# A change to a kernel

A Trainium2 kernel in Tile. Each change is traced through the code before it is run; then its result is given, and at the end why.

## The inputs

From the reference program:

~~~python
kernel_name = 'mk_adaln_d1_jaxref_r4_48d38d'
~~~

The reference program's inputs, by name, type and shape:

~~~text
L0_attn_x: float32 [4, 1024, 256]
L0_attn_w_qkv: float32 [768, 256]
L0_attn_b_qkv: float32 [768]
L0_attn_w_o: float32 [256, 256]
L0_attn_b_o: float32 [256]
L0_ffn_gate_weight: float32 [32, 256]
L0_ffn_e_score_correction_bias: float32 [32]
L0_ffn_experts_gate_up: float32 [32, 256, 256]
L0_ffn_experts_down: float32 [32, 256, 128]
L0_ffn_shared_gate_w: float32 [256, 256]
L0_ffn_shared_up_w: float32 [256, 256]
L0_ffn_shared_down_w: float32 [256, 256]
L0_c: float32 [4, 256]
L0_wmod: float32 [256, 1536]
~~~

## The kernel

This version passes the check below. Parts that the changes do not touch are left out, as marked.

~~~python
from contextlib import ExitStack
import concourse.bass as bass
import concourse.tile as tile
from concourse import mybir
from concourse.masks import make_identity
from concourse._compat import with_exitstack
F32 = mybir.dt.float32
I32 = mybir.dt.int32
AF = mybir.ActivationFunctionType
ALU = mybir.AluOpType
AX = mybir.AxisListType
P = 128
B, S, D = 4, 1024, 256
H, HD = 16, 16
NG = H // 4
VD = HD + 1
VW = H * VD + 15
VW += VW % 2
NT = B * S // P
TB = S // P
KK = D // P
E, I, TOP_K, N_GROUP, TOPK_GROUP = 32, 128, 6, 8, 4
GS = E // N_GROUP
GROUPS = ((0, 1, 2), (3,))
ROUTE_SCALE = 2.5
EPS = 1e-5
ROWS = [len(bs) * S * TOP_K for bs in GROUPS]
SURE = -(-(ROWS[0] - E * (P - 1)) // P) // 4 * 4
MOST = ROWS[0] // P
TAIL = sum(ROWS) // P
SUM = TAIL + E
XW = D + 16
ASIDE = (SUM + 1) * P
LOWEST = -3.0e38
TAKEN = 3.0e38
# ... lines 36 to 57 left out
):
    nc = tc.nc
    const = ctx.enter_context(tc.tile_pool(name="const", bufs=1))
    psum = ExitStack()
    ps1 = psum.enter_context(tc.tile_pool(name="ps1", bufs=7, space=bass.MemoryType.PSUM))
    ps2 = psum.enter_context(tc.tile_pool(name="ps2", bufs=1, space=bass.MemoryType.PSUM))
    def bank(name):
        return ps1.tile([P, 512], F32, tag="bank", name=name)
    x_sb = const.tile([P, NT, D], F32, name="x_sb")
    x_v = x.rearrange("(t p) d -> p t d", p=P)
    out_v = out.rearrange("(t p) d -> p t d", p=P)
    nc.sync.dma_start(out=x_sb[:, 0:TB, :], in_=x_v[:, 0:TB, :])
    ident = const.tile([P, P], F32, name="ident")
    make_identity(nc, ident)
    nhalf = const.tile([P, TB], F32, name="nhalf")
    nc.gpsimd.memset(nhalf, -0.5)
    sa = const.tile([P, KK, B], F32, name="sa")
    ca1 = const.tile([P, KK, B], F32, name="ca1")
    dram = ctx.enter_context(tc.tile_pool(name="dram", bufs=2, space=bass.MemoryType.DRAM))
    mod_rows = dram.tile([B, 4, D], F32, name="mod_rows", bufs=1)
    def run(*steps):
        steps = list(steps)
        while steps:
            for s in list(steps):
                if next(s, s) is s:
                    steps.remove(s)
    def chain(*parts):
        for p in parts:
            yield from p
    lnp = ctx.enter_context(tc.tile_pool(name="lnp", bufs=2))
    fr1 = ctx.enter_context(tc.tile_pool(name="fr1", bufs=1))
    fr2 = ctx.enter_context(tc.tile_pool(name="fr2", bufs=2))
    fr3 = ctx.enter_context(tc.tile_pool(name="fr3", bufs=3))
    fr4 = ctx.enter_context(tc.tile_pool(name="fr4", bufs=B))
    proj = ExitStack()
    prp = proj.enter_context(tc.tile_pool(name="prp", bufs=1, side="right"))
    wq_sb = prp.tile([P, KK, D], F32, name="wq_sb")
    wk_sb = prp.tile([P, KK, D], F32, name="wk_sb")
    wv_sb = prp.tile([P, KK, VW], F32, name="wv_sb")
    bq_sb = prp.tile([P, KK], F32, name="bq_sb")
    bk_sb = prp.tile([P, KK], F32, name="bk_sb")
    bv_sb = prp.tile([P, VW], F32, name="bv_sb")
    attn = ExitStack()
    ap3 = attn.enter_context(tc.tile_pool(name="ap3", bufs=3))
    wp = attn.enter_context(tc.tile_pool(name="wp", bufs=1))
    vp = attn.enter_context(tc.tile_pool(name="vp", bufs=2))
    with tc.tile_pool(name="setup", bufs=1) as sp:
        cT_sb = sp.tile([P, KK, B], F32, name="cT_sb")
        wmod_sb = sp.tile([P, KK, 6 * D], F32, name="wmod_sb")
# ... lines 107 to 113 left out
        for b in range(1, B):
            nc.sync.dma_start(
                out=x_sb[:, b * TB : (b + 1) * TB, :], in_=x_v[:, b * TB : (b + 1) * TB, :]
            )
        sc = sp.tile([P, KK, B], F32, name="sc")
# ... lines 119 to 135 left out
        rows = sp.tile([B, 4, D], F32, name="rows")
# ... lines 137 to 148 left out
        for part in (0, 3):
            row = rows[:, part, :]
            sgn = sp.tile([B, D], F32, name=f"sgn_{part}", tag="sgn")
            nc.vector.tensor_scalar(sgn, row, 0.0, 2.0, ALU.is_ge, ALU.mult)
            neg = sp.tile([B, D], F32, name=f"neg_{part}", tag="neg")
            nc.vector.tensor_scalar(neg, row, -1.0, 0.25, ALU.mult, ALU.max)
            nc.vector.tensor_max(row, row, neg)
            nc.vector.scalar_tensor_tensor(row, sgn, -1.0, row, ALU.add, ALU.mult)
        nc.sync.dma_start(out=mod_rows[:, :, :], in_=rows)
    def statistics_steps(t0, n, name, res):
        st = lnp.tile([P, TB, 6], F32, name=f"st_{name}_{t0}", tag="st")
        mv = lnp.tile([P, TB, 2], F32, name=f"mv_{name}_{t0}", tag="mv")
# ... lines 161 to 165 left out
        ve = lnp.tile([P, TB], F32, name=f"ve_{name}_{t0}", tag="ve")
        rstd = lnp.tile([P, TB], F32, name=f"rstd_{name}_{t0}", tag="rstd")
# ... lines 168 to 170 left out
    def layernorm_T(b, scale1, shift, dst):
# ... lines 172 to 175 left out
        for half in range(2):
            xn = fr2.tile([P, 4, D], F32, name=f"xn_{b}_{half}", tag="turn")
# ... lines 178 to 196 left out
    gate_sb = fr1.tile([P, KK, E], F32, name="gate_sb")
    eb_sb = fr1.tile([P, E], F32, name="eb_sb")
    nc.scalar.dma_start(out=gate_sb, in_=gateT)
    nc.scalar.dma_start(out=eb_sb, in_=ebias.partition_broadcast(P))
    ones = fr1.tile([P, P], F32, name="ones")
    nc.gpsimd.memset(ones, 1.0)
    before = fr1.tile([P, P], F32, name="before")
    nc.gpsimd.affine_select(
        before, ones, pattern=[[1, P]], compare_op=ALU.is_gt, fill=0.0, base=0,
        channel_multiplier=-1,
    )
    upto = fr1.tile([P, P], F32, name="upto")
# ... lines 209 to 212 left out
    going = fr1.tile([P, E * TB], F32, name="going")
    nc.gpsimd.memset(going, 1.0)
    nc.gpsimd.memset(going.rearrange("p (e t) -> p e t", t=TB)[:, :, 0:1], 0.0)
    thresholds = fr1.tile([E, NT], F32, name="thresholds")
    own = fr1.tile([P, SUM], F32, name="own")
    tails = fr1.tile([P, E], F32, name="tails")
    slots = fr1.tile([P, TOP_K], F32, name="slots")
    sources = fr1.tile([P, NT], F32, name="sources")
# ... lines 221 to 233 left out
    xd = dram.tile([SUM * P, XW], F32, name="xd", bufs=1)
    yd = dram.tile([ASIDE + sum(ROWS), D], F32, name="yd", bufs=1)
    paces, copies = [], []
    def after(instruction, names):
        for name in names:
            tc.add_manual_dep(
                instruction.ins, name,
                mybir.DependencyInfo(mybir.DependencyClass.Sync, mybir.DependencyReason.DATA),
                reason="order",
            )
    def clear_steps():
        zero = prp.tile([P, XW], F32, name="zero")
        nc.gpsimd.memset(zero, 0.0)
        rows = xd[SURE * P :, :].rearrange("(n r p) d -> n p r d", p=P, r=8)
        for i in range((SUM - SURE) // 8):
            clear = nc.scalar.dma_start(
                out=rows[i], in_=zero.unsqueeze(1).to_broadcast([P, 8, XW])
            )
            after(clear, paces[-1:])
            yield
    h2s, h2ds, chosens, combs, ranks, carries, counts, bases, placed = ({} for _ in range(9))
    places, weights, numbers, scatters, backs = ({} for _ in range(5))
    def temp(b, slot, a, c):
        t = fr1.tile([P, TB * (E + 8)], F32, name=f"temp_{b}_{slot}", tag=f"temp{slot}")
        return t[:, : a * c].rearrange("p (a c) -> p a c", c=c)
    def small(name, *shape, dtype=F32):
        return fr1.tile(list(shape), dtype, name=name, tag=name.split("_", 1)[0])
    def front_steps(b):
        mods = small(f"mods_{b}", P, 2, D)
        nc.sync.dma_start(out=mods, in_=mod_rows[b, 1:3, :].partition_broadcast(P))
        res = []
        h2d = h2ds[b] = dram.tile([S, D], F32, name=f"h2d_{b}", bufs=1)
        logits = temp(b, 0, TB, E)
        eng = nc.gpsimd if b + 1 < B else nc.vector
        for half in range(2):
# ... lines 269 to 278 left out
            if b == B - 1 and half == 0:
                rows = fr2.tile([P, 4, XW], F32, name=f"rows_{b}", tag="turn")
            else:
                if b not in h2s:
                    h2s[b] = fr2.tile([P, TB, XW], F32, name=f"h2_{b}", tag="h2")
                if b == B - 1:
                    nc.sync.dma_start(
                        out=h2s[b][:, :4, :D],
                        in_=h2d[: 4 * P, :].rearrange("(t p) d -> p t d", p=P),
                    )
                rows = h2s[b][:, t0 : t0 + 4, :]
            for t in range(4):
                h = rows[:, t, :D]
                x_t = x_sb[:, b * TB + t0 + t, :]
                if b == B - 1:
                    nc.scalar.activation(
                        h, x_t, AF.Identity, scale=rstd[:, t : t + 1], bias=shift[:, t : t + 1]
                    )
                else:
# ... lines 298 to 303 left out
            for _ in range(2):
                yield
            nc.sync.dma_start(out=tokens, in_=rows[:, :, :D])
            h2T = fr2.tile([P, KK, 512], F32, name=f"h2T_{b}_{half}", tag="turn")
            for kk in range(KK):
# ... lines 309 to 315 left out
            for i in range(0, 4, 2):
# ... lines 317 to 328 left out
                yield
        score = temp(b, 1, TB, E)
        nc.scalar.activation(score, logits, AF.Sigmoid)
        yield
        sfc = temp(b, 2, TB, E)
        nc.vector.tensor_add(sfc, score, eb_sb.unsqueeze(1).to_broadcast([P, TB, E]))
        gsc = small(f"gsc_{b}", P, TB, N_GROUP + 4)
# ... lines 336 to 352 left out
        nc.vector.tensor_scalar(gmask, grep[:, :, :N_GROUP], TAKEN, None, ALU.is_ge)
        msc = temp(b, 3, TB, E + 8)
        nc.gpsimd.memset(msc, LOWEST)
        mm = temp(b, 0, TB, E)
        nc.vector.tensor_mul(
            mm.rearrange("p t (g s) -> p t g s", s=GS),
# ... lines 359 to 368 left out
        nc.vector.memset(m8[:, :, TOP_K:], LOWEST)
        mrep = temp(b, 2, TB, E + 8)
        for t in range(TB):
            nc.vector.match_replace(mrep[:, t, :], m8[:, t, :], msc[:, t, :], TAKEN)
            if t % 4 == 3:
                yield
        chosen = chosens[b] = fr3.tile([P, E, TB], F32, name=f"chosen_{b}", tag="chosen")
        chosen_t = chosen.rearrange("p e t -> p t e")
        nc.vector.tensor_scalar(chosen_t, mrep[:, :, :E], TAKEN, None, ALU.is_ge)
        comb = combs[b] = fr3.tile([P, TB, E], F32, name=f"comb_{b}", tag="comb")
# ... lines 379 to 387 left out
        yield
        flat = chosen.rearrange("p e t -> p (e t)")
        sums = temp(b, 1, E, TB)
        nc.vector.tensor_tensor_scan(
            sums.rearrange("p e t -> p (e t)"), going, flat, 0.0, ALU.mult, ALU.add
        )
        earlier = temp(b, 2, 1, E * TB)[:, 0, :]
        nc.vector.tensor_sub(earlier, sums.rearrange("p e t -> p (e t)"), flat)
        yield
        pr = bank(f"pr_{b}")
        nc.tensor.matmul(pr[:, : E * TB], ones, earlier, start=True, stop=False)
        nc.tensor.matmul(pr[:, : E * TB], before, flat, start=False, stop=True)
        first = b == 0
        rank = ranks[b] = fr3.tile([P, E, TB], F32, name=f"rank_{b}", tag="rank")
# ... lines 402 to 414 left out
        carry = carries[b] = fr3.tile([P, E], F32, name=f"carry_{b}", tag="carry")
        count = counts[b] = fr3.tile([E, 1], F32, name=f"count_{b}", tag="count")
# ... lines 417 to 423 left out
    def count_blocks(gi, rows, n):
        above = small(f"above_{gi}", E, NT)[:, :n]
        nc.vector.tensor_scalar(above, thresholds[:, :n], rows, None, ALU.is_lt)
        need = fr1.tile([E, P], F32, name="need") if gi == 0 else temp(B, 2, 1, P)[:E, 0, :]
        nc.vector.tensor_reduce(need[:, 0:1], above, AX.X, ALU.add)
        nc.vector.tensor_scalar(need, ones[:E, :], need[:, 0:1], None, ALU.mult)
        return need
    needs, ends, bounds, deltas = [], [], [], []
    def base_steps(gi):
        rows = small(f"rows_{gi}", E, 2)
# ... lines 434 to 438 left out
        need = count_blocks(gi, rows[:, 0:1], (NT - TB, TB)[gi])
        needs.append(need)
        yield
        pb = bank(f"pb_{gi}")
        parts = [(need, before, upto)] + [(n, ones, ones) for n in needs[:gi]]
        for i, (n, to_all, to_own) in enumerate(parts):
            first, last = i == 0, i == len(parts) - 1
            nc.tensor.matmul(pb[:, :E], n, to_all[:E, :E], start=first, stop=last)
        for i, (n, to_all, to_own) in enumerate(parts):
            first, last = i == 0, i == len(parts) - 1
            nc.tensor.matmul(
                pb[:E, E : E + 1], to_own[:E, :E], n[:, 0:1], start=first, stop=last
# ... lines 451 to 453 left out
        base, bound, delta = (
            fr1.tile([P, E], F32, name=f"{name}_{gi}") for name in ("base", "bound", "delta")
# ... lines 456 to 462 left out
        else:
# ... lines 464 to 466 left out
            nc.vector.tensor_sub(delta, delta, tails)
        bounds.append(bound)
        deltas.append(delta)
        end = fr1.tile([E, 1], F32, name=f"end_{gi}")
        nc.vector.tensor_scalar(end, pb[:E, E : E + 1], float(P), None, ALU.mult)
        ends.append(end)
        yield
        s0, s1 = ((0, SURE), (SURE, TAIL))[gi]
        pe = bank(f"pe_{gi}")
        for i, end in enumerate(ends):
            past = temp(B + gi, i, 1, s1 - s0)[:E, 0, :]
            nc.vector.tensor_scalar(past, own[:E, s0:s1], end, None, ALU.is_ge)
            nc.tensor.matmul(
# ... lines 480 to 482 left out
        number = numbers[gi] = fr1.tile([1, s1 - s0], I32, name=f"number_{gi}")
        whose = pe[0:1, : s1 - s0]
        if gi == 1:
            again, whose = (temp(B, i, 1, s1 - s0)[0:1, 0, :] for i in (2, 3))
            nc.vector.tensor_scalar(again, pe[0:1, : s1 - s0], float(E), float(E), ALU.is_ge, ALU.mult)
            nc.vector.tensor_sub(whose, pe[0:1, : s1 - s0], again)
        nc.vector.tensor_scalar(number, whose, float(E - 1), float(2 * I), ALU.min, ALU.mult)
        yield
    def place_step(gi, b):
        place, far = temp(b, 1, E, TB), temp(b, 3, E, TB)
        for_all = [t.unsqueeze(2).to_broadcast([P, E, TB]) for t in (bounds[gi], deltas[gi], bases[gi])]
        nc.vector.tensor_tensor(far, ranks[b], for_all[0], ALU.is_ge)
        nc.vector.tensor_mul(far, far, for_all[1])
        nc.vector.tensor_add(place, ranks[b], for_all[2])
        nc.vector.tensor_add(place, place, far)
        nc.vector.tensor_mul(place, place, chosens[b])
        return place
    def place_steps(gi, bs):
        for b in bs:
            place = place_step(gi, b)
            p8 = placed[b] = fr4.tile([P, TB, 8], F32, name=f"p8_{b}", tag="p8")
            yield
            for t in range(TB):
                nc.vector.max(p8[:, t, :], place[:, :, t])
                if t % 4 == 3:
                    yield
            pi = places[b] = fr4.tile([P, TB, 8], I32, name=f"pi_{b}", tag="pi")
            nc.vector.tensor_scalar(pi, p8, -1.0, 0.0, ALU.add, ALU.max)
    def weight_steps(gi, b):
        place = place_step(gi, b)
        wk = weights[b] = fr4.tile([P, TB, 8], F32, name=f"wk_{b}", tag="wk")
        yield
        for k in range(TOP_K):
            is_k = temp(b, 2, TB, E)
            nc.vector.tensor_tensor(
                is_k, place.rearrange("p e t -> p t e"),
                placed[b][:, :, k : k + 1].to_broadcast([P, TB, E]), ALU.is_equal,
            )
            nc.vector.tensor_mul(is_k, is_k, combs[b])
            nc.vector.tensor_reduce(wk[:, :, k], is_k, AX.X, ALU.add)
            yield
    def scatter_steps(gi):
        scatters[gi] = []
        order = GROUPS[gi][1:] + GROUPS[gi][:1]
        for n, b in enumerate(order):
# ... lines 528 to 532 left out
            for t in range(TB):
                if t == 4 and n == 1:
                    c = order[2]
                    h2s[c] = fr2.tile([P, TB, XW], F32, name=f"h2_again_{c}", tag="h2")
# ... lines 537 to 539 left out
                for k in range(TOP_K):
                    i = nc.gpsimd.indirect_dma_start(
                        out=xd[:, :],
                        out_offset=bass.IndirectOffsetOnAxis(
                            ap=places[b][:, t, k : k + 1], axis=0
                        ),
                        in_=h2s[b][:, t, :], in_offset=None,
                    )
                    scatters[gi].append(i.ins.name)
                    tc.declare_no_dep(i.ins, group="scatter", reason="rows of their own")
                    tc.add_to_no_dep_group("scatter", i.ins)
                    if gi == 1:
                        tc.declare_no_dep(i.ins, group="later", reason="rows of the other group")
                        tc.add_to_no_dep_group("later", i.ins)
                    after(i, paces[-1:])
                    yield
    ap1 = attn.enter_context(tc.tile_pool(name="ap1", bufs=1))
    ap2 = attn.enter_context(tc.tile_pool(name="ap2", bufs=2))
    wo_sb = ap1.tile([P, KK, D], F32, name="wo_sb")
    bo_sb = ap1.tile([P, D], F32, name="bo_sb")
# ... lines 560 to 562 left out
    for i in range(3):
        qTs.append(wp.tile([P, S], F32, name=f"qT_{i}"))
        kTs.append(wp.tile([P, S], F32, name=f"kT_{i}"))
        nc.gpsimd.memset(kTs[i], 1.0)
    for i in range(2):
        mxs.append(wp.tile([P, TB, P], F32, name=f"mx_{i}"))
        nc.gpsimd.memset(mxs[i], 0.0)
    NU = B * NG
    NQ = 4 * TB
    hT, v_sb, qcs, kcs, parts, pTs, pos, ovs, ocs, rds, gas = ({} for _ in range(11))
    def hT_steps(b):
        hT[b] = prp.tile([P, KK, S], F32, name=f"hT_{b}", tag="hT")
        yield from layernorm_T(b, ca1, sa, hT[b])
    def v_step(b, i):
        t, cols = i // 2, slice(i % 2 * VW // 2, (i % 2 + 1) * VW // 2)
        if i == 0:
            v_sb[b] = vp.tile([P, TB, VW], F32, name=f"v_{b}", tag="v")
        pv = bank(f"pv_{b}_{i}")
        for kk in range(KK):
            nc.tensor.matmul(
                pv[:, : VW // 2], hT[b][:, kk, t * P : (t + 1) * P], wv_sb[:, kk, cols],
                start=(kk == 0), stop=(kk == KK - 1),
            )
        nc.vector.tensor_add(v_sb[b][:, t, cols], pv[:, : VW // 2], bv_sb[:, cols])
    def project(n, i):
        b, hg = divmod(n, NG)
        ch = hg // 2
        if i == 0:
            qcs[n] = prp.tile([P, S], F32, name=f"qc_{n}", tag="qc")
            kcs[n] = prp.tile([P, S], F32, name=f"kc_{n}", tag="kc")
        w, cols = (wq_sb, wk_sb)[i // 4], slice(i % 4 * 256, (i % 4 + 1) * 256)
        pq = bank(f"pq_{n}_{i}")
        for kk in range(KK):
# ... lines 596 to 599 left out
        if w is wq_sb:
            q_v = qcs[n].rearrange("p (j c a) -> p j c a", j=4, c=4)
            nc.scalar.activation(
                q_v[:, :, :, i % 4 * 16 : (i % 4 + 1) * 16],
                pq[:, :256].rearrange("p (a c j) -> p j c a", c=4, j=4),
                AF.Identity, bias=bq_sb[:, ch : ch + 1],
            )
        else:
            nc.scalar.activation(
                kcs[n][:, cols], pq[:, :256], AF.Identity, bias=bk_sb[:, ch : ch + 1]
            )
    def spread(n):
        nc.gpsimd.memset(qTs[n % 3], 0.0)
        for src, dst in ((qcs[n - n % 2], qTs[n % 3]), (kcs[n - n % 2], kTs[n % 3])):
            for g in range(4):
                r0 = (n % 2 * 4 + g) * HD
                nc.sync.dma_start(out=dst[32 * g : 32 * g + HD, :], in_=src[r0 : r0 + HD, :])
    def maxima(n, m):
        if m == 0:
            parts[n] = vp.tile([P, 2, TB, 4], F32, name=f"part_{n}", tag="part")
# ... lines 620 to 630 left out
    def take_off_maxima(n, half):
        mx, part, qT = mxs[n % 2], parts[n], qTs[n % 3]
        tiles = slice(4 * half, 4 * half + 4)
        nc.vector.tensor_max(
            mx[:, tiles, :].rearrange("p i (g r) -> p i g r", r=32)[:, :, :, HD],
            part[:, 0, tiles, :], part[:, 1, tiles, :],
        )
        pmx = bank(f"pmx_{n}_{half}")
        for i in range(4):
            nc.tensor.transpose(pmx[:, i * P : (i + 1) * P], mx[:, half * 4 + i, :], ident)
        cols = slice(half * 512, (half + 1) * 512)
        nc.vector.tensor_sub(qT[:, cols], qT[:, cols], pmx)
    def exponentials(n, m):
        half, kc, pr = m // 16, m // 2 % TB, 1 - m % 2
        if m % 2 == 0:
            pTs[n, half, kc] = ap3.tile([P, 4, 512], F32, name=f"pT_{n}_{half}_{kc}", tag="pT")
        for g in (2 * pr, 2 * pr + 1):
# ... lines 648 to 653 left out
            )
            e = nc.scalar.activation(pTs[n, half, kc][:, g, :], s2, AF.Exp, scale=1.0 / HD**0.5)
            yield
        paces.append(e.ins.name)
    def values(n, half, kc):
        b, hg = divmod(n, NG)
        if kc == 0:
            pos[n, half] = ps2.tile([P, 512], F32, name=f"po_{n}_{half}", tag="po")
        for g in range(4):
            v0 = (hg * 4 + g) * VD
            nc.tensor.matmul(
                pos[n, half][32 * g : 32 * g + 32, :],
                v_sb[b][:, kc, v0 : v0 + 32], pTs[n, half, kc][:, g, :],
                start=(kc == 0), stop=(kc == TB - 1),
            )
    def take_values(n, half):
        if half == 0:
            ovs[n] = ap2.tile([P, 2, 512], F32, name=f"ov_{n}", tag="ov")
        nc.vector.tensor_copy(ovs[n][:, half, :], pos[n, half])
    def gather(n):
        b = n // NG
        if n % NG == 0:
            gas[b] = ap2.tile([P, D], F32, name=f"ga_{b}", tag="ga")
            nc.sync.dma_start(out=gas[b], in_=mod_rows[b, 0, :].partition_broadcast(P))
        sums = ap2.tile([64, 64], F32, name=f"sums_{n}", tag="sums")
        sums_v = sums.rearrange("(r g) a -> g r a", g=4)
        for g in range(4):
            nc.sync.dma_start(
                out=sums_v[g],
                in_=ovs[n][32 * g + HD : 32 * g + VD, :, :].rearrange(
# ... lines 684 to 686 left out
        od = dram.tile([2, 8, HD, 4, 64], F32, name=f"od_{n}", tag="od")
        for g in range(4):
            nc.sync.dma_start(
                out=od[:, :, :, g, :].rearrange("k r d a -> d (k r) a"),
                in_=ovs[n][32 * g : 32 * g + HD, :, :].rearrange("d i (r a) -> d (i r) a", a=64),
            )
        ocs[n] = ap2.tile([P, 2, 4, 64], F32, name=f"oc_{n}", tag="oc")
        nc.sync.dma_start(
            out=ocs[n].rearrange("p k g a -> p k (g a)"),
            in_=od.rearrange("k r d g a -> (r d) k (g a)"),
        )
        nc.vector.reciprocal(sums, sums)
        inv = dram.tile([2, 8, 4, 64], F32, name=f"inv_{n}", tag="inv")
        nc.sync.dma_start(out=inv.rearrange("k r g a -> (k r g) a"), in_=sums)
        rds[n] = ap1.tile([P, 2, 4, 64], F32, name=f"rd_{n}", tag="rd")
        for r in range(8):
            nc.sync.dma_start(
                out=rds[n][r * HD : (r + 1) * HD, :, :, :].rearrange("d k g a -> d k (g a)"),
                in_=inv[:, r, :, :].rearrange("k g a -> k (g a)").partition_broadcast(HD),
            )
    def beside(n):
        return nc.gpsimd if n < NU - 4 else nc.vector
    def normalize(n):
        beside(n).tensor_mul(
            ocs[n].rearrange("p k g a -> p (k g a)"), ocs[n].rearrange("p k g a -> p (k g a)"),
            rds[n].rearrange("p k g a -> p (k g a)"),
        )
    def project_out(n, i):
# ... lines 715 to 723 left out
        tmp = ap2.tile([P, D], F32, name=f"tmp_{n}_{i}", tag="tmp")
# ... lines 725 to 730 left out
    def load_gb(b):
        if b not in gbs:
            gbs[b] = f2.tile([P, D], F32, name=f"gb_{b}", tag="gb")
            nc.sync.dma_start(out=gbs[b], in_=mod_rows[b, 3, :].partition_broadcast(P))
        return gbs[b]
    def four_tiles(name, src, queue):
        xg = fr2.tile([P, 4, XW], F32, name=f"xg_{name}", tag="turn")
        return xg, queue.dma_start(out=xg[:, :, : src.shape[2]], in_=src)
    def turned(name, xg):
        pt = bank(f"px_{name}").rearrange("p (k j r) -> p k j r", k=KK, j=2)
        for j in range(2):
            for kk in range(KK):
                nc.tensor.transpose(pt[:, kk, j, :], xg[:, j, kk * P : (kk + 1) * P], ident)
        xT = f2.tile([P, KK, 2, P], F32, name=f"xT_{name}", tag="xT")
        nc.scalar.copy(xT, pt)
        return xT
    def shared_steps(items, stores=()):
        halves = [(b, n // 2) for b, n in items if n % 2 == 0]
        xg, xT = {}, {}
        def load(k):
            if k < len(halves):
                b, h = halves[k]
                hv = h2ds[b].rearrange("(n j p) d -> n p j d", p=P, j=4)
                xg[b, h] = four_tiles(f"sh_{b}_{h}", hv[h], nc.scalar if k else nc.sync)[0]
        def turn(k):
            if k < len(items):
                b, n = items[k]
                rows = xg[b, n // 2][:, n % 2 * 2 : n % 2 * 2 + 2, :D]
                xT[k] = turned(f"sh_{b}_{n}", rows)
        def up(k):
            if k % 2 == 0:
# ... lines 762 to 765 left out
            for s in range(2):
                gu = bank(f"gu_{b}_{n}_{s}").rearrange("p (j r) -> p j r", j=2)
                for j in range(2):
                    for kk in range(KK):
                        nc.tensor.matmul(
                            gu[:, j, :], sw1[:, s, kk, j * I : (j + 1) * I],
                            xT[k][:, kk, :, :].rearrange("p j r -> p (j r)"),
                            start=(kk == 0), stop=(kk == KK - 1),
                        )
                sg = f2.tile([P, 256], F32, name=f"ssg_{b}_{n}_{s}", tag="sg")
                paces.append(nc.scalar.activation(sg, gu[:, 0, :], AF.Silu).ins.name)
                a = f2.tile([P, 256], F32, name=f"sa_{b}_{n}_{s}", tag=("a", "aT")[s])
                nc.vector.tensor_mul(a, sg, gu[:, 1, :])
                acts[k].append(a)
                yield
        def down(k):
# ... lines 782 to 791 left out
            so = f3.tile([P, 2, D], F32, name=f"so_{b}_{n}", tag="y")
# ... lines 793 to 796 left out
            i = nc.vector.tensor_add(x_sb[:, t : t + 2, :], x_sb[:, t : t + 2, :], so)
            copies.append(i.ins.name)
            if b in stores:
                nc.sync.dma_start(out=out_v[:, t : t + 2, :], in_=x_sb[:, t : t + 2, :])
        acts = {}
        load(0)
        yield
        turn(0)
        for k in range(len(items)):
            yield from up(k)
            if k > 0:
                down(k - 1)
            yield
        down(len(items) - 1)
    def expert_steps(gi):
        xv = xd.rearrange("(n j p) d -> n p j d", p=P, j=4)
        backs[gi] = []
        fours = (
            range(SURE // 4),
            [*range(TAIL // 4, SUM // 4), *range(SURE // 4, MOST // 4), *range(MOST // 4, TAIL // 4)],
        )[gi]
        n_pairs = len(fours) * 2
        xg, xT, aT, ex, to = {}, {}, {}, {}, {}
        def load(m):
            f = fours[m]
            xg[m], ins = four_tiles(f"{gi}_{m}", xv[f], nc.sync)
            if gi == 0:
                tc.declare_no_dep(ins.ins, group="later", reason="rows of the other group")
                tc.add_to_no_dep_group("later", ins.ins)
            for g in range(gi + 1):
                assert len(scatters[g]) == len(GROUPS[g]) * TB * TOP_K
                after(ins, scatters[g])
        def address(m):
            slot = f4.tile([P, 4, TOP_K], F32, name=f"slot_{gi}_{m}", tag="slot")
# ... lines 831 to 834 left out
            )
            after(i, copies[-1:])
            nc.vector.tensor_mul(slot, slot, slots.unsqueeze(1).to_broadcast([P, 4, TOP_K]))
            number = f4.tile([P, 4], F32, name=f"slotn_{gi}_{m}", tag="slotn")
            nc.vector.tensor_reduce(number, slot, AX.X, ALU.add)
            nc.vector.tensor_add(number, number, xg[m][:, :, D + 8])
            to[m] = f4.tile([P, 4], I32, name=f"to_{gi}_{m}", tag="to")
            f = fours[m]
            nc.vector.tensor_max(to[m], number, own[:, 4 * f : 4 * f + 4])
        def turn(n):
            xT[n] = turned(f"{gi}_{n}", xg[n // 2][:, n % 2 * 2 : n % 2 * 2 + 2, :D])
        def up(n):
            ex[n] = []
            for j in range(2):
                i = 4 * fours[n // 2] + n % 2 * 2 + j
                if i >= TAIL:
                    ex[n].append((i - TAIL) * 2 * I)
                    continue
                i -= gi * SURE
                reg = regs[2 * (n % 3) + j]
                nc.tensor.reg_load(reg, numbers[gi][0:1, i : i + 1])
                ex[n].append(nc.tensor.snap(reg, min_val=0, max_val=(E - 1) * 2 * I))
            pg = bank(f"pg_{gi}_{n}").rearrange("p (j i) -> p j i", j=2)
            for j in range(2):
                for kk in range(KK):
                    nc.tensor.matmul(
                        pg[:, j, :], xT[n][:, kk, j, :],
                        wgu[:, kk, bass.ds(ex[n][j], 2 * I)],
                        start=(kk == 0), stop=(kk == KK - 1),
                    )
            sg = f2.tile([P, 2, I], F32, name=f"sg_{gi}_{n}", tag="sg")
            paces.append(nc.scalar.activation(sg, pg[:, :, :I], AF.Silu).ins.name)
            a = f2.tile([P, 2, I], F32, name=f"a_{gi}_{n}", tag="a")
            nc.vector.tensor_mul(a, sg, pg[:, :, I:])
            return a
        def turn_back(n, a):
            pt = bank(f"pa_{gi}_{n}")
            for j in range(2):
                nc.tensor.transpose(pt[:, j * P : (j + 1) * P], a[:, j, :], ident)
            aT[n] = f2.tile([P, 2, P], F32, name=f"aT_{gi}_{n}", tag="aT")
            i = nc.vector.tensor_copy(aT[n], pt[:, : 2 * P].rearrange("p (j r) -> p j r", j=2))
            copies.append(i.ins.name)
        def down(n):
            py = bank(f"py_{gi}_{n}").rearrange("p (j d) -> p j d", j=2)
            for j in range(2):
                nc.tensor.matmul(
                    py[:, j, :], aT[n][:, j, :], wdn[:, bass.ds(ex[n][j], D)],
                    start=True, stop=True,
                )
            y = f3.tile([P, 2, D], F32, name=f"y_{gi}_{n}", tag="y")
            nc.scalar.copy(y, py)
            for j in range(2):
# ... lines 887 to 890 left out
                    ),
                    in_=y[:, j, :], in_offset=None,
                )
                backs[gi].append(i.ins.name)
                tc.declare_no_dep(i.ins, group="back", reason="rows of their own")
                tc.add_to_no_dep_group("back", i.ins)
                if gi == 1 and n >= (MOST - SURE + E) // 2:
                    tc.declare_no_dep(i.ins, group="last", reason="rows of the other group")
                    tc.add_to_no_dep_group("last", i.ins)
        load(0)
        if gi == 1:
            yield
        load(1)
        turn(0)
        turn(1)
        address(0)
        load(2)
        a = {}
        for n in range(n_pairs + 2):
            if n < n_pairs:
                a[n] = up(n)
            if n + 2 < n_pairs:
                turn(n + 2)
            if 0 <= n - 1 < n_pairs:
                turn_back(n - 1, a[n - 1])
            if n > 1:
                down(n - 2)
            if n % 2 and n + 1 < n_pairs:
                address(n // 2 + 1)
                if n + 5 < n_pairs:
                    load(n // 2 + 3)
            yield
    ring = []
    n_ring = 0
    def combine_steps():
        yv = yd[ASIDE:, :].rearrange("(t p k) d -> t p k d", p=P, k=TOP_K)
        summed, done = [], []
        def finish(t, acc):
            nc.vector.tensor_add(x_sb[:, t, :], x_sb[:, t, :], acc)
            done.append(t)
            if len(done) > 1:
                store()
        def store():
            t = done.pop(0)
            nc.sync.dma_start(out=out_v[:, t, :], in_=x_sb[:, t, :])
        tiles = [(b, t) for b in range(B) for t in range(TB)]
        pieces = [[] for _ in tiles]
        def load(k, i):
            nonlocal n_ring
            if k < len(tiles):
                b, t = tiles[k]
                gi = int(b in GROUPS[1])
                of_blocks = backs[0] + backs[1][: (MOST - SURE + E, SUM - SURE)[gi]]
                assert len(of_blocks) == (MOST + E, SUM)[gi]
                pieces[k].append(ring[n_ring % len(ring)])
                n_ring += 1
                ins = nc.sync.dma_start(
                    out=pieces[k][i], in_=yv[b * TB + t, :, 2 * i : 2 * i + 2, :]
                )
                if gi == 0:
                    tc.declare_no_dep(ins.ins, group="last", reason="rows of the other group")
                    tc.add_to_no_dep_group("last", ins.ins)
                after(ins, of_blocks)
        def by_tensor(m, b, t, acc, gb):
            diag = (
                f2.tile([P, 4, P], F32, name=f"diag_{m}", tag="xT"),
                f2.tile([P, 2, P], F32, name=f"diag2_{m}", tag="a"),
            )
            pd = bank(f"pd_{m}")
            for k in range(TOP_K):
                d = diag[k // 4][:, k % 4, :]
                nc.scalar.activation(d, ident, AF.Identity, scale=weights[b][:, t, k : k + 1])
            for k in range(TOP_K):
                nc.tensor.matmul(
                    pd[:, :D], diag[k // 4][:, k % 4, :], pieces[m][k // 2][:, k % 2, :],
                    start=(k == 0), stop=(k == TOP_K - 1),
                )
            nc.vector.tensor_mul(acc, pd[:, :D], gb)
        for k, i in ((0, 0), (0, 1), (0, 2), (1, 0), (1, 1)):
            load(k, i)
        yield
        for m, (b, t) in enumerate(tiles):
            if t == 0:
                gb = fp.tile([P, D], F32, name=f"gc_{b}", tag="gc")
                nc.sync.dma_start(out=gb, in_=mod_rows[b, 3, :].partition_broadcast(P))
            acc = pieces[m][0][:, 0, :]
            if m % 2 and not blocks_left:
                by_tensor(m, b, t, acc, gb)
                summed.append((b * TB + t, acc))
                if len(summed) > 1:
                    finish(*summed.pop(0))
                for k, i in ((m + 1, 2), (m + 2, 0), (m + 2, 1)):
                    load(k, i)
                yield
                continue
            nc.scalar.activation(acc, acc, AF.Identity, scale=weights[b][:, t, 0:1])
            for k in range(1, TOP_K):
                if k == 4:
                    yield
                i = nc.vector.scalar_tensor_tensor(
                    acc, pieces[m][k // 2][:, k % 2, :], weights[b][:, t, k : k + 1], acc,
                    ALU.mult, ALU.add,
                )
                if k % 3 == 1:
                    after(i, copies[-1:])
            nc.gpsimd.tensor_mul(acc, acc, gb)
            summed.append((b * TB + t, acc))
            if len(summed) > 1:
                finish(*summed.pop(0))
            for k, i in ((m + 1, 2), (m + 2, 0), (m + 2, 1)):
                load(k, i)
            yield
        finish(*summed.pop(0))
        store()
    jobs = {}
    def at(quad, fn, *args):
        jobs.setdefault(quad, []).append(lambda: fn(*args))
    for b in range(B):
        q = NQ * NG * b
        if b > 0:
            steps = hT_steps(b)
            for k in (10, 11, 12, 13, 14, 15, 16, 17, 25, 26, 27, 29, 31):
                at(q - 3 * NQ + k, lambda s=steps: next(s, None))
            for i in range(8):
                at(q - (2 - i // 4) * NQ + 3 + 2 * (i % 4), project, NG * b, i)
            for i in range(16):
                at(q - (2 - i // 6) * NQ + 11 + 2 * (i % 6) + (i % 6 > 3) * 6, v_step, b, i)
            at(q - NQ + 12, spread, NG * b)
        else:
            for i in range(16):
                at(2 * i + 1, v_step, 0, i)
        for i in range(8):
            at(q + (i // 4) * NQ + 3 + 2 * (i % 4), project, NG * b + 2, i)
        at(q + 2, spread, NG * b + 1)
        at(q + NQ + 12, spread, NG * b + 2)
        at(q + 2 * NQ + 2, spread, NG * b + 3)
    for n in range(NU):
        q = NQ * n
        at(q + 19, take_off_maxima, n, 0)
        at(q + NQ + 1, take_off_maxima, n, 1)
        at(q + NQ + 18, take_values, n, 0)
        last = q + 2 * NQ + 2
        at(last, take_values, n, 1)
        at(last, gather, n)
        if n < NU - 1:
# ... lines 1036 to 1039 left out
    for k in range((SUM - SURE) // 8):
        at(NQ + 8 + 16 * k, lambda: next(clear, None))
    fronts = {b: front_steps(b) for b in range(B)}
    def both(*steps):
        steps = list(steps)
        while steps:
            for s in list(steps):
                if next(s, s) is s:
                    steps.remove(s)
            yield
# ... lines 1050 to 1052 left out
    for b in range(2):
        for k in range(4 * NQ):
            at(NQ * (NG * b + 5) + 25 + k, lambda s=fronts[b]: next(s, None))
    def third(k):
        for _ in range(2 if k > 14 and k % 2 else 1):
            if next(routing, routing) is routing:
                next(placing, None)
                n_scatters = 1 if k >= NQ * NU - NQ * (NG * 2 + 5) - 25 or k % 2 else 2
                for _ in range(n_scatters):
                    next(scattering, None)
                break
    for k in range(13):
        at(NQ * (NG * 2 + 3) + 30 + 2 * k, lambda: next(fronts[2], None))
    n_quads = NQ * (NU + 1) + 3
    for k in range(n_quads - NQ * (NG * 2 + 5) - 25):
        at(NQ * (NG * 2 + 5) + 25 + k, third, k)
    for k in range(13):
        at(NQ * NU + 2 + 2 * k, lambda: next(fronts[3], None))
    def switch():
        nonlocal fp, f2, f3, f4, sw1, sw2
        proj.close()
        fp, f2, f3, f4 = (
            ctx.enter_context(
                tc.tile_pool(name=f"f{n}", bufs=n, side="right", reuse_waits="tile")
# ... lines 1077 to 1079 left out
        sw1 = fp.tile([P, 2, KK, 2 * I], F32, name="sw1")
        sw2 = fp.tile([P, 2, D], F32, name="sw2")
        nc.sync.dma_start(out=sw1, in_=sguT.rearrange("s p k i -> p s k i"))
        nc.sync.dma_start(out=sw2, in_=sdnT.rearrange("s p d -> p s d"))
        for b in range(2):
            load_gb(b)
    fp = f2 = f3 = f4 = sw1 = sw2 = None
    at(NQ * NU + 1, switch)
    at(NQ * NU + 28, lambda: next(shared, None))
    shared = shared_steps([(n // 4, n % 4) for n in range(10)])
    run(hT_steps(0))
    for i in range(8):
        project(0, i)
    spread(0)
    for quad in range(n_quads):
        products = []
        n, m = divmod(quad - NQ, NQ)
        if 0 <= n < NU:
            products.append(exponentials(n, m))
        n, m = divmod(quad, NQ)
        if n < NU:
            products.append(maxima(n, m))
        run(*products)
        n, m = divmod(quad - NQ - 4, NQ)
        if 0 <= n < NU and m % 2 == 0:
            values(n, m // 16, m // 2 % TB)
        for job in jobs.get(quad, ()):
            job()
    psum.close()
    ps1 = ctx.enter_context(
        tc.tile_pool(name="ps1f", bufs=8, space=bass.MemoryType.PSUM, reuse_waits="tile")
# ... lines 1111 to 1114 left out
    for n, _ in enumerate(shared):
        if n < 8:
            next(weighing, None)
        elif n == 8:
            normalize(NU - 1)
        elif n == 10:
            for i in range(2):
                project_out(NU - 1, i)
            attn.close()
            wide = ctx.enter_context(tc.tile_pool(name="wide", bufs=1, reuse_waits="tile"))
            wgu = wide.tile([P, KK, E * 2 * I], F32, name="wgu")
            wdn = wide.tile([P, E * D], F32, name="wdn")
            assert D == 2 * I
            for q in range(4):
                w = slice(q * E * D // 4, (q + 1) * E * D // 4)
                for kk in range(KK):
                    nc.sync.dma_start(out=wgu[:, kk, w], in_=guT[:, kk, w])
                nc.sync.dma_start(out=wdn[:, w], in_=dnT[:, w])
        elif n > 10:
            next(routing, None)
        for _ in range(1 + (n % 4 > 0)):
            next(scattering, None)
    run(scattering)
    weighing = chain(weighing, weight_steps(0, 1), weight_steps(0, 2))
    n = 0
    for k, _ in enumerate(expert_steps(0)):
        if next(routing, routing) is not routing:
            if k % 2:
                next(routing, None)
        else:
            next(weighing, None)
            n += 1
            if n % 8 < 5:
                next(sending, None)
    shared = shared_steps([(2, 2), (2, 3), (3, 0), (3, 1)], ())
    blocks = expert_steps(1)
    for n, _ in enumerate(shared):
        for _ in range(2):
            next(sending, None)
        next(weighing, None)
        if n == 9:
            run(sending)
            next(blocks)
    weighing = chain(weighing, weight_steps(1, 3))
    for i in range(2):
        rows = fr2.tile([P, TB, XW], F32, name=f"y_rows_{i}", tag="h2")
        ring.extend(rows[:, j : j + 2, :D] for j in range(0, TB, 2))
    combining = None
    blocks_left = True
    for k, _ in enumerate(blocks):
        next(weighing, None)
        if combining is None and len(backs[1]) >= MOST - SURE + E:
            combining = combine_steps()
        if combining is not None:
            for _ in range(1 + k % 2):
                next(combining, None)
    blocks_left = False
    for n, _ in enumerate(shared_steps([(3, 2), (3, 3)])):
        for _ in range(2):
            next(combining, None)
    run(combining)
def _layout(i):
    import numpy as np
    f = {k: np.asarray(v) for k, v in i.items()}
    def chunks(a):
        return a.reshape(KK, P, -1).transpose(1, 0, 2)
    qkv = f["L0_attn_w_qkv"].reshape(H, 3, HD, D)
    qkv_b = f["L0_attn_b_qkv"].reshape(H, 3, HD)
    wv = np.zeros((D, VW), np.float32)
    wv[:, : H * VD].reshape(D, H, VD)[:, :, :HD] = qkv[:, 2].transpose(2, 0, 1)
    bv = np.zeros((1, VW), np.float32)
    bv[0, : H * VD].reshape(H, VD)[:, :HD] = qkv_b[:, 2]
    bv[0, : H * VD].reshape(H, VD)[:, HD] = 1.0
    wo = f["L0_attn_w_o"].T.reshape(4, 4, HD, D).transpose(1, 0, 2, 3)
    gu = f["L0_ffn_experts_gate_up"].transpose(0, 2, 1)
    sg, su = f["L0_ffn_shared_gate_w"], f["L0_ffn_shared_up_w"]
    sgu = np.stack([np.concatenate([sg[s], su[s]]).T for s in (slice(0, I), slice(I, 2 * I))])
    return {
        "x": f["L0_attn_x"].reshape(NT * P, D),
        "cT": chunks(f["L0_c"].T),
        "wmod": chunks(f["L0_wmod"]),
        "wqT": chunks(qkv[:, 0].reshape(D, D).T),
        "wkT": chunks(qkv[:, 1].reshape(D, D).T),
        "wvT": chunks(wv),
        "bq": qkv_b[:, 0].reshape(KK, P).T,
        "bk": qkv_b[:, 1].reshape(KK, P).T,
        "bv": bv,
        "woT": chunks(wo.reshape(D, D)),
        "bo": f["L0_attn_b_o"].reshape(1, D),
        "gateT": chunks(f["L0_ffn_gate_weight"].T),
        "ebias": f["L0_ffn_e_score_correction_bias"].reshape(1, E),
        "guT": gu.reshape(E, KK, P, 2 * I).transpose(2, 1, 0, 3).reshape(P, KK, -1),
        "dnT": f["L0_ffn_experts_down"].transpose(2, 0, 1).reshape(I, -1),
        "sguT": sgu.reshape(2, KK, P, 2 * I).transpose(0, 2, 1, 3),
        "sdnT": f["L0_ffn_shared_down_w"].T.reshape(2, I, D),
    }
def kernel(**inputs):
# ... lines 1212 to 1216 left out
    for name, a in _layout(inputs).items():
        a = np.ascontiguousarray(a)
        arrays[f"in_{name}_dram"] = a
        args.append(
            nc.dram_tensor(
# ... lines 1222 to 1224 left out
    args.append(nc.dram_tensor("out_dram", (NT * P, D), F32, kind="ExternalOutput").ap())
# ... lines 1226 to 1230 left out
~~~

## The check

Each version is built for the chip and then run in the instruction-level simulator with its race detector on. The run must end, and the outputs must be finite and agree with the reference within bounds. A version can fail by a data race, a semaphore race, a deadlock, NaN or inf, wrong values, a read of memory that it has not written, or a refusal by the build. The simulator fills memory that was never written with NaN and refuses most reads of bytes that still belong to an earlier tile. Tile gives a tile its slot at its first write; tiles of one tag take their slots in the order in which the code first writes them, while other ready work may be reordered; a deadlock over slots is found when the kernel is built. The race detector takes semaphore waits and drains, with what follows from them, as order. Queue order serves between TensorE's matmuls and transposes, except in the row-tile case below; on another engine it does not order a compute instruction's write after an earlier compute instruction's read, whatever the distance. It also counts as data races, when nothing orders them, two engines on one PSUM bank and 32-partition quadrant, reads included; two matmuls from different row tiles of one tiling mode into one bank and quadrant; and two Pool instructions in which different Q7 cores both read or both write the same 16 partitions, the cores being counted from each operand's start partition. A wait on an engine's compute instruction covers its earlier compute instructions. Most reads of SBUF or PSUM bytes last written under another tensor's name are refused, padding included.

## Change 1, to the kernel above

~~~diff
--- before.py
+++ after.py
@@ -920,6 +920,7 @@
                 if n + 5 < n_pairs:
                     load(n // 2 + 3)
             yield
+    rest = []
     ring = []
     n_ring = 0
     def combine_steps():
@@ -937,7 +938,7 @@
         pieces = [[] for _ in tiles]
         def load(k, i):
             nonlocal n_ring
-            if k < len(tiles):
+            if k < len(tiles) and len(pieces[k]) <= i:
                 b, t = tiles[k]
                 gi = int(b in GROUPS[1])
                 of_blocks = backs[0] + backs[1][: (MOST - SURE + E, SUM - SURE)[gi]]
@@ -953,8 +954,8 @@
                 after(ins, of_blocks)
         def by_tensor(m, b, t, acc, gb):
             diag = (
-                f2.tile([P, 4, P], F32, name=f"diag_{m}", tag="xT"),
-                f2.tile([P, 2, P], F32, name=f"diag2_{m}", tag="a"),
+                f3.tile([P, 4, P], F32, name=f"diag_{m}", tag="y"),
+                f2.tile([P, 2, P], F32, name=f"diag2_{m}", tag="sg"),
             )
             pd = bank(f"pd_{m}")
             for k in range(TOP_K):
@@ -966,6 +967,17 @@
                     start=(k == 0), stop=(k == TOP_K - 1),
                 )
             nc.vector.tensor_mul(acc, pd[:, :D], gb)
+        def load_rest():
+            flat = [wgu[:, kk, :] for kk in range(KK)] + [wdn]
+            places = [w[:, c * 1536 : (c + 1) * 1536] for w in flat for c in range(E * D // 1536)]
+            for k, (b, t) in enumerate(tiles):
+                n = len(pieces[k])
+                if n < 3:
+                    rows = places.pop(0).rearrange("p (k d) -> p k d", d=D)[:, 2 * n :, :]
+                    pieces[k].extend(rows[:, 2 * i : 2 * i + 2, :] for i in range(3 - n))
+                    ins = nc.sync.dma_start(out=rows, in_=yv[b * TB + t, :, 2 * n :, :])
+                    after(ins, backs[0] + backs[1])
+        rest.append(load_rest)
         for k, i in ((0, 0), (0, 1), (0, 2), (1, 0), (1, 1)):
             load(k, i)
         yield
@@ -973,17 +985,19 @@
             if t == 0:
                 gb = fp.tile([P, D], F32, name=f"gc_{b}", tag="gc")
                 nc.sync.dma_start(out=gb, in_=mod_rows[b, 3, :].partition_broadcast(P))
-            acc = pieces[m][0][:, 0, :]
+            acc = temp(B + 1 + m, m % 4, 1, D)[:, 0, :]
             if m % 2 and not blocks_left:
                 by_tensor(m, b, t, acc, gb)
                 summed.append((b * TB + t, acc))
-                if len(summed) > 1:
+                if len(summed) > 2:
                     finish(*summed.pop(0))
                 for k, i in ((m + 1, 2), (m + 2, 0), (m + 2, 1)):
                     load(k, i)
                 yield
                 continue
-            nc.scalar.activation(acc, acc, AF.Identity, scale=weights[b][:, t, 0:1])
+            nc.scalar.activation(
+                acc, pieces[m][0][:, 0, :], AF.Identity, scale=weights[b][:, t, 0:1]
+            )
             for k in range(1, TOP_K):
                 if k == 4:
                     yield
@@ -995,12 +1009,13 @@
                     after(i, copies[-1:])
             nc.gpsimd.tensor_mul(acc, acc, gb)
             summed.append((b * TB + t, acc))
-            if len(summed) > 1:
+            if len(summed) > 2:
                 finish(*summed.pop(0))
             for k, i in ((m + 1, 2), (m + 2, 0), (m + 2, 1)):
                 load(k, i)
             yield
-        finish(*summed.pop(0))
+        while summed:
+            finish(*summed.pop(0))
         store()
     jobs = {}
     def at(quad, fn, *args):
@@ -1144,15 +1159,15 @@
         else:
             next(weighing, None)
             n += 1
-            if n % 8 < 5:
+            if n % 8 < 7:
                 next(sending, None)
-    shared = shared_steps([(2, 2), (2, 3), (3, 0), (3, 1)], ())
+    shared = shared_steps([(2, 2), (2, 3)], ())
     blocks = expert_steps(1)
     for n, _ in enumerate(shared):
         for _ in range(2):
             next(sending, None)
         next(weighing, None)
-        if n == 9:
+        if n == 4:
             run(sending)
             next(blocks)
     weighing = chain(weighing, weight_steps(1, 3))
@@ -1169,9 +1184,9 @@
             for _ in range(1 + k % 2):
                 next(combining, None)
     blocks_left = False
-    for n, _ in enumerate(shared_steps([(3, 2), (3, 3)])):
-        for _ in range(2):
-            next(combining, None)
+    rest[0]()
+    for n, _ in enumerate(shared_steps([(3, 0), (3, 1), (3, 2), (3, 3)])):
+        next(combining, None)
     run(combining)
 def _layout(i):
     import numpy as np
~~~

### Trace

1. The diff, hunk by hunk.
 - `rest = []` is a holder for one closure.
 - The inner `load` gains the guard `len(pieces[k]) <= i`.
 - `by_tensor` takes its diagonals from f3 tag "y" and f2 tag "sg" instead of f2 tags "xT" and "a".
 - New `load_rest` puts the remaining yd rows into slices of `wgu` and `wdn`.
 - `acc` moves from a ring piece to `temp(B + 1 + m, m % 4, 1, D)`, in fr1 tags temp0 to temp3. `summed` is held one tile longer and drained by a `while`.
 - `sending` is stepped at `n % 8 < 7` instead of `< 5`.
 - The middle shared call keeps only (2,2) and (2,3), and its trigger moves from 9 to 4.
 - The last shared call has (3,0) to (3,3), with one combine step per yield, after `rest[0]()`.

2. Constants. ROWS is [18432, 6144]. 18432 - 4064 = 14368, rounded up to 113 blocks, so SURE = 112. MOST = 144, TAIL = 192, SUM = 224. For gi = 1 `fours` has 8 + 8 + 12 = 28 entries, so `n_pairs` = 56 and the loop runs n = 0..57. `backs[0]` and `backs[1]` each end with 112 names, which agrees with the assert: 112 + 64 = 176 = MOST + E.

3. Is the trigger n == 4 ever met? `shared_steps` yields once after `load(0)`. Each item then gives two yields in the printed part of `up` and one in the loop: 1 + 3·2 = 7, so n = 0..6. Ten items give 31 and four give 13, which fits the old triggers of 10 and 9. Lines 762 to 765 are left out, but an extra yield there would only lengthen the loop. At n = 4 `run(sending)` completes `scatters[1]` to 8·6 = 48, and `next(blocks)` then does only `load(0)`, whose assert needs that 48. Met.

4. Can the "turn" tag (fr2, two slots) jam there? The only half is (2,1), so the shared xg takes one slot and block load 0 the other. n = 4 falls inside `up(1)`, whose matmul reads `xT[1]`, so the shared xg has already been transposed. Block `load(1)` therefore takes a slot whose readers all precede it. `load(2)` follows `turn(0)`, `turn(1)` and `address(0)`, the readers of load 0. No cycle.

5. Faster `sending`. The scatters go to `xd` with groups "scatter" and "later", as before, and gi = 0 loads declare "later". Those loads read blocks 0..111, while the gi = 1 expert blocks come from 112 upward. `scatter_steps` is partly left out; the printed lines add only `paces[-1:]` waits, which point backward in the code. A different pace changes no dependency's direction.

6. How far does combining get before `rest[0]()`? `down(31)` runs at n = 33 and makes `len(backs[1])` 64, so combining begins at k = 33. From k = 33 to 57 there are 13 odd and 12 even values: 26 + 12 = 38 steps. One goes to the initial loads; 36 finish m = 0..17 at two yields each; the last stops m = 18 at `if k == 4: yield`. `rest.append(load_rest)` ran on the first step, so `rest[0]` exists.

7. Pieces at that moment. After m = 17 the loads are (18,2), (19,0), (19,1), so tiles up to 18 have three pieces, tile 19 two, and tiles 20 to 31 none. `load_rest` thus uses 1 + 12 = 13 places. Each flat width is 8192 and 8192 // 1536 = 5, giving 15 places. For tile 19, n = 2: rows is `[:, 4:, :]`, two rows, one piece, source `4:`. For tile 20, n = 0: six rows, three pieces. When m = 18 resumes, `load(19, 2)` meets length 3 > 2 and is skipped, as are (20,0) and (20,1). Indices close, including the last tile: `load(32, …)` fails `k < len(tiles)`.

8. Does the DMA into `wgu`/`wdn` overtake expert matmuls that read through `bass.ds(...)`? `after(ins, backs[0] + backs[1])` waits for every scatter of y. Each scatter follows `nc.scalar.copy(y, py)`, which follows `down(n)`'s matmuls on `wdn`; these follow `aT`, hence the `up(n)` matmuls on `wgu`. All 56 pairs of both groups are covered, so every weight read precedes the overwrite. The later reads use the same tensor names and exactly the bytes loaded. The same wait covers the yd rows being read.

9. Ring overwrite. Up to tile 19 the entry is 3k + i modulo 8. Loading (m+2, 1), entry 3m + 7, reuses 3m - 1, the third piece of m - 1, already read in code order. `acc` no longer lives there, so the extra delay of `finish` holds no ring entry.

10. Temp slots: could a held `place` (temp1) or `is_k` (temp2) still be read after `acc` claims the slot, making a deadlock? `weight_steps` yields 7 times. Even if all four batches remained, that is 28 yields; k = 0..33 gives 34 calls of `next(weighing, None)` before combining starts. The weights are therefore complete and their temps read. The initial definition of `weighing` is among omitted lines, but batches 1, 2 and 3 are chained visibly, leaving batch 0. `routing` and `sending` precede the block loop. Among the accs, `len(summed) > 2` finishes m - 2 after m; slot m % 4 recurs at m + 4. At most three are live in four slots. A width of 256 fits the 320 of each temp. The repeated name temp_5_0 is like temp_b_1, already repeated by `score`, `sums` and `place`.

11. New tags in `by_tensor`. "y" holds [P,2,D] = 512 words and diag is 4·128 = 512; "sg" holds 256 and diag2 is 256. Each tile is written, read by the matmuls and finished inside one `by_tensor` call; `sg` in `up` is likewise used at once. "a" and "xT", which shared items hold across yields, are no longer touched. No slot order cycle appears.

12. Operands. ScalarE reads an SBUF piece and writes an SBUF temp; VectorE multiplies one PSUM operand, `pd`, by SBUF `gb` into `acc`; GpSimd multiplies SBUF only. The Trainium skill's PSUM page bars GpSimd and DMA from PSUM, and none is given it. Matmul moving pieces are [128, 256] in SBUF. All legal.

13. Could a tile of batch 3 be stored before its shared addend arrives, now that (3,0) and (3,1) run late? The final shared loop gives 13 combine steps from the middle of m = 18. Step 1 ends 18, 2 does 19, 3-4 do 20, 5 does 21, 6-7 do 22, 8 does 23, 9-10 do 24, 11 does 25, 12-13 do 26. At m = 26 `finish` takes tile 24, and `store` takes tile 23. Tile 24 is stored only when 25 finishes, at m = 27 inside `run(combining)`, after `down(3)` ended the shared generator. Tiles 16 to 23 got their shared sums in earlier calls. Every output has both addends.

14. The tail. After m = 31 `summed` holds 30 and 31; the `while` finishes both, each storing the previous tile, and the last `store()` writes 31. All 32 tiles are stored.

15. Weighing. No fault was found. The riskiest new access is the DMA over the expert weights, closed by `after(ins, backs[0] + backs[1])`; next is the late shared sum for tiles 24 to 31, closed by the step count in 13. The remaining doubt lies in omitted lines of `shared_steps` and the scatter setup. The forecast is that the version passes.

Verdict before the run: it passes the check (chance of passing: 87 in 100).

### Result

The version passed the check.

## Why change 1 passed

A near version deadlocked:

~~~text
DeadlockException: Deadlock detected!
Tile gc_3_16736 (needed by I-16737, InstDMACopy from kernel.py::987) is waiting for a slot of tag 'gc' of pool 'f1' (bufs=1); all of that tag's slots are held by gc_2_16485.
Tile diag_19_16591 (needed by I-16594, InstActivation from kernel.py::963) is waiting for a slot of tag 'xT' of pool 'f2' (bufs=2); all of that tag's slots are held by xT_sh_3_0_16570, xT_sh_3_1_16579.
Tile temp_31_2_16793 (needed by I-16794, InstActivation from kernel.py::998) is waiting for a slot of tag 'temp2' of pool 'fr1' (bufs=1); all of that tag's slots are held by temp_27_2_16672.
[cut]
~~~

From that version to this one:

~~~diff
--- before.py
+++ after.py
@@ -955,6 +955,6 @@
         def by_tensor(m, b, t, acc, gb):
             diag = (
-                f2.tile([P, 4, P], F32, name=f"diag_{m}", tag="xT"),
-                f2.tile([P, 2, P], F32, name=f"diag2_{m}", tag="a"),
+                f3.tile([P, 4, P], F32, name=f"diag_{m}", tag="y"),
+                f2.tile([P, 2, P], F32, name=f"diag2_{m}", tag="sg"),
             )
             pd = bank(f"pd_{m}")
~~~

The place most easily broken is the slot order between `by_tensor` and the shared experts, now interleaved at `next(combining, None)`. A shared item writes `xT` in `turn` and reads it in the matmuls of both `s` passes of `up`, with a `yield` after each pass. The second combine step, between the two passes of item (3,0), runs `by_tensor` for m = 19.

In the near version `diag_19` asks there for tag `xT`. The message says that both slots of that tag are held by `xT_sh_3_0` and `xT_sh_3_1`. The first still has its s = 1 matmuls to come, later in the code. Those write a new `bank` tile, and tiles of one tag are first written in code order, so they likely queue behind `pd_19`, which needs `diag_19`. That closes the cycle; the bank link is not in the message. The waits of `gc_3` and `temp_31_2` belong to later tiles, m = 24 and m = 26, and are likely consequences.

Here `tag="y"` and `tag="sg"` replace those tags. A `sg` tile is consumed by `tensor_mul` before the yield, and the diagonals are read by matmuls in the same call, so neither waits on code after a yield. The deciding rule, slots given in code order, comes from the stated check. In the kernel before the change the last shared loop took two combine steps per yield, so by the same count m = 19 ran at its first yield, before `turn(0)` wrote any `xT`, and m = 21 ran after both passes of the first item.

On a chip. No chip run of this version is shown, and a pass in the simulator leaves that open.

The trace in hindsight. The forecast was right. Step 11 decided it: "`a` and `xT`, which shared items hold across yields, are no longer touched", and both new tags are finished at once. Step 13's count puts tile 19 at the second combine step, which is exactly where the near version's `diag_19` stuck, though the trace did not join the two. Recounted: 38 combine steps, 13 of 15 places, 28 weighing yields within 34 calls, and tile 24 stored at m = 27. Steps 3, 5 and 10 touched left-out lines and said so or allowed for them; the result settles those doubts for the simulator only.

To carry over. When a generator that allocates tiles is re-paced against another, check at each yield whether a shared tag's slots are held by tiles whose last reads come later in the code, and whether those reads must queue behind the new tile.
